# Two conditioned layers with attention and a selective scan

A Trainium2 kernel in raw Bass, and a series of changes to it. Each change is traced through the code, then its result is given.

The kernel handles eight batches in three stages: `setup` prepares conditioning vectors, `attend` runs the attention work, and `mix` runs a convolution, a selective scan and the output projections. `attend` and `mix` each give every engine its own instruction stream with a hardware loop over `b`, and pass intermediate results through DRAM tensors such as `x1_d`, `xm_d` and `attn_d`. TensorE fills PSUM banks that VectorE and ScalarE drain, while gpsimd forms one of the scan's two inputs and the sync queue moves data. Counting semaphores order everything: most wait targets in the loops are a per-batch total times `b` plus a position within the batch. On VectorE, `Link` counts completions on a semaphore of its own so that dependent steps on that one engine stay ordered.

## The inputs

The reference program's inputs, by name, type and shape:

~~~text
x: float32 [8, 512, 512]
cond_2048: float32 [8, 1024]
mask_BxS_ik0: int32 [8, 512]
L0_cond_norm_scale: float32 [512]
L0_cond_norm_bias: float32 [512]
L0_cond_Wq: float32 [512, 512]
L0_cond_bq: float32 [512]
L0_cond_Wk: float32 [512, 512]
L0_cond_bk: float32 [512]
L0_cond_Wv: float32 [512, 512]
L0_cond_bv: float32 [512]
L0_cond_film_emb_W: float32 [1024, 1024]
L0_cond_film_emb_b: float32 [1024]
L0_cond_film_norm_scale: float32 [512]
L0_cond_film_norm_bias: float32 [512]
L0_cond_film_out_W: float32 [512, 512]
L0_cond_film_out_b: float32 [512]
L1_cond_ln1_g: float32 [512]
L1_cond_ln1_b: float32 [512]
L1_cond_Wqkv: float32 [512, 1536]
L1_cond_bqkv: float32 [1536]
L1_cond_Wproj: float32 [512, 512]
L1_cond_bproj: float32 [512]
L1_cond_W_ada: float32 [1024, 1536]
L1_cond_b_ada: float32 [1536]
L1_cond_W_in: float32 [512, 2048]
L1_cond_W_conv: float32 [1024, 1, 4]
L1_cond_b_conv: float32 [1024]
L1_cond_W_x: float32 [1024, 96]
L1_cond_W_dt: float32 [64, 1024]
L1_cond_b_dt: float32 [1024]
L1_cond_A_log: float32 [1024, 16]
L1_cond_D_param: float32 [1024]
L1_cond_W_out: float32 [1024, 512]
L1_cond_ln2_g: float32 [1024]
L1_cond_ln2_b: float32 [1024]
L1_cond_W_full: float32 [1024, 512]
L1_cond_b_full: float32 [512]
~~~

## The kernel

This version passes the check below. Parts that the changes do not touch are left out, as marked.

~~~python
from contextlib import ExitStack
import numpy as np
import concourse.bass as bass
from concourse import mybir
ALU = mybir.AluOpType
ACT = mybir.ActivationFunctionType
F32 = mybir.dt.float32
I32 = mybir.dt.int32
AX = mybir.AxisListType.X
P = 128
B, T, D, E = 8, 512, 512, 1024
TT, DC, EC = T // P, D // P, E // P
H0, DH0 = 16, 32
H1, DH1 = 8, 64
DI, N, RANK, TAPS = 1024, 16, 64, 4
IC = DI // P
QUAD = 4
XD = RANK + 2 * N
EPS = 1e-5
MASKED = -float(2 ** 100)
SOFTPLUS_LINEAR = 30.0
VECTORS = [
    ("L0_cond_norm_scale", 0, DC), ("L0_cond_norm_bias", 0, DC), ("L0_cond_bk", 0, DC),
    ("L0_cond_film_norm_scale", 0, DC), ("L0_cond_film_norm_bias", 0, DC),
    ("L1_cond_ln1_g", 0, DC), ("L1_cond_ln1_b", 0, DC), ("L1_cond_bqkv", 0, 2 * DC),
    ("L1_cond_b_conv", 0, IC), ("L1_cond_b_dt", 0, IC), ("L1_cond_D_param", 0, IC),
    ("L1_cond_ln2_g", 0, 2 * DC), ("L1_cond_ln2_b", 0, 2 * DC),
]
COL, NCOL = {}, 0
# ... lines 30 to 33 left out
NCUR = VALID + TT
class Link:
    def __init__(self, eng, sem, per):
        self.eng, self.sem, self.per = eng, sem, per
    def begin(self, b):
        self.base, self.n = b * self.per, 0
# ... lines 40 to 43 left out
    def end(self):
        assert self.n == self.per, (self.n, self.per)
def build(nc, a, out):
    ctx = ExitStack()
    with ctx:
        def sem(name, c=ctx):
            return c.enter_context(nc.semaphore(name))
        def sb(name, shape, dt=F32, c=ctx):
            return c.enter_context(nc.sbuf_tensor(name, shape, dt))
        x1_d = nc.dram_tensor("x1_d", (B, T, D), F32, kind="Internal").ap()
        xm_d = nc.dram_tensor("xm_d", (B, P, DC, T), F32, kind="Internal").ap()
        attn_d = nc.dram_tensor("attn_d", (B, T, D), F32, kind="Internal").ap()
        gate_d = nc.dram_tensor("gate_d", (B, D), F32, kind="Internal").ap()
        b_d = nc.dram_tensor("b_d", (B, N, T), F32, kind="Internal").ap()
        bank = [ctx.enter_context(nc.psum_tensor(f"bank{i}", [P, 512], F32)) for i in range(8)]
# ... lines 59 to 64 left out
        def col(name, c):
            return cols[:, COL[name] + c:COL[name] + c + 1]
# ... lines 67 to 69 left out
def setup(nc, a, bank, ident, cols, bq8, aneg, convw, per_batch, gate_d):
    ctx = ExitStack()
    with ctx:
        def sem(name):
            return ctx.enter_context(nc.semaphore(name))
        def sb(name, shape, dt=F32):
            return ctx.enter_context(nc.sbuf_tensor(name, shape, dt))
# ... lines 77 to 99 left out
            def _(sp):
                sp.dma_start(cond[:], a["cond_2048"]).then_inc(cond_in, 16)
                for name, first, n in VECTORS:
                    src = a[name][first:first + n * P].rearrange("(c p) -> c p", p=P)
                    sp.dma_start(vecrows[COL[name]:COL[name] + n, :], src).then_inc(vec_in, 16)
                sp.dma_start(maskrows[:], a["mask_BxS_ik0"].rearrange("b (t p) -> (b t) p", p=P)).then_inc(mask_in, 16)
                sp.dma_start(wfilm[:], a["L0_cond_film_emb_W"].rearrange("(c p) n -> p c n", p=P)).then_inc(film_in, 16)
                sp.dma_start(film_bias[:], a["L0_cond_film_emb_b"].rearrange("(o n) -> o n", o=1).to_broadcast([B, 2 * D])).then_inc(film_in, 16)
                sp.wait_ge(rows_done, 5)
                sp.dma_start(gate_d, ada[:, 2 * D:3 * D]).then_inc(gate_out, 16)
                sp.wait_ge(gate_out, 16)
            @block.gpsimd
            def _(pool):
                nc.gpsimd.memset(zeros[:], 0.0).then_inc(zeroed, 1)
                pool.wait_ge(zeroed, 1)
                nc.gpsimd.affine_select(out=ident[:], in_=zeros[:], compare_op=ALU.not_equal, fill=1.0, base=0,
                                        pattern=[[-1, P]], channel_multiplier=1).then_inc(ident_done, 1)
            @block.scalar
            def _(act):
                act.dma_start(aneg[:], a["L1_cond_A_log"].rearrange("(c p) n -> p c n", p=P)).then_inc(par_in, 16)
                act.dma_start(convw[:], a["L1_cond_W_conv"].rearrange("(c p) o k -> p c (o k)", p=P)).then_inc(par_in, 16)
                act.dma_start(wada[:], a["L1_cond_W_ada"].rearrange("(c p) n -> p c n", p=P)).then_inc(ada_in, 16)
                act.dma_start(ada_bias[:], a["L1_cond_b_ada"].rearrange("(o n) -> o n", o=1).to_broadcast([B, 3 * D])).then_inc(ada_in, 16)
                act.wait_ge(cond_in, 16)
                nc.scalar.activation(scond[:], cond[:], ACT.Silu).then_inc(silu_done, 1)
                act.wait_ge(par_in, 32)
                nc.scalar.activation(aneg[:], aneg[:], ACT.Exp).then_inc(a_exp, 1)
            @block.tensor
            def _(pe):
                pe.wait_ge(ident_done, 1)
                pe.wait_ge(vec_in, 16 * len(VECTORS))
                nc.tensor.transpose(bank[0][:, 0:NCOL], vecrows[0:NCOL, :], ident[0:NCOL, 0:NCOL]).then_inc(turned, 1)
                pe.wait_ge(valid_done, 1)
                nc.tensor.transpose(bank[1][:, 0:B * TT], validrows[:], ident[0:B * TT, 0:B * TT]).then_inc(turned, 1)
                pe.wait_ge(silu_done, 1)
                for c in range(EC):
                    last = nc.tensor.transpose(bank[2][:, c * B:(c + 1) * B], scond[:, c * P:(c + 1) * P], ident[0:B, 0:B])
                last.then_inc(turned, 1)
                pe.wait_ge(condT_done, 1)
                for w, arrived, first, n in ((wfilm, film_in, 3, 2), (wada, ada_in, 5, 3)):
                    pe.wait_ge(arrived, 32)
                    for j in range(n):
                        for c in range(EC):
                            last = nc.tensor.matmul(bank[first + j][0:B, :], condT[:, c, :], w[:, c, j * D:(j + 1) * D],
                                                    start=(c == 0), stop=(c == EC - 1))
                        last.then_inc(cond_mm, 1)
                pe.wait_ge(rows_done, 5)
                for i in range(4 * DC):
                    src = film if i < 2 * DC else ada
                    j = i % (2 * DC)
                    last = nc.tensor.transpose(bank[0][:, i * B:(i + 1) * B], src[:, j * P:(j + 1) * P], ident[0:B, 0:B])
                last.then_inc(rows_turned, 1)
            @block.vector
            def _(dve):
                link = Link(dve, own, 100)
                link.begin(0)
                dve.wait_ge(mask_in, 16)
                nc.vector.tensor_scalar(validrows[:], maskrows[:], 1.0, None, ALU.not_equal).then_inc(valid_done, 1)
                dve.wait_ge(turned, 1)
                link(nc.vector.tensor_copy(cols[:], bank[0][:, 0:NCOL]))
                i = COL["L1_cond_bqkv"]
                nc.vector.tensor_scalar(bq8[:], cols[:, i:i + DC], DH1 ** -0.5, None, ALU.mult)
                dve.wait_ge(turned, 2)
                nc.vector.tensor_copy(per_batch[:, :, VALID:VALID + TT], bank[1][:, 0:B * TT].rearrange("p (b t) -> p b t", t=TT))
                dve.wait_ge(turned, 3)
                nc.vector.tensor_copy(condT[:], bank[2][:, 0:EC * B].rearrange("p (c b) -> p c b", b=B)).then_inc(condT_done, 1)
                dve.wait_ge(a_exp, 1)
                nc.vector.tensor_scalar(aneg[:], aneg[:], -1.0, None, ALU.mult)
                for j in range(5):
                    rows, bias, k = (film, film_bias, j) if j < 2 else (ada, ada_bias, j - 2)
                    dve.wait_ge(film_in if j < 2 else ada_in, 32)
                    dve.wait_ge(cond_mm, j + 1)
                    nc.vector.tensor_tensor(rows[:, k * D:(k + 1) * D], bank[3 + j][0:B, :], bias[:, k * D:(k + 1) * D],
                                            ALU.add).then_inc(rows_done, 1)
                dve.wait_ge(rows_turned, 1)
                t = bank[0][:, 0:4 * DC * B].rearrange("p (k c b) -> p k c b", k=4, b=B)
                for i, (g, bb, sc, sh, at_a, at_b) in enumerate((
                        ("L0_cond_film_norm_scale", "L0_cond_film_norm_bias", 0, 1, FILM_A, FILM_B),
                        ("L1_cond_ln1_g", "L1_cond_ln1_b", 3, 2, LN1_A, LN1_B))):
                    link(nc.vector.tensor_scalar(scale1[:, i], t[:, sc], 1.0, None, ALU.add))
                    for at, v in ((at_a, g), (at_b, bb)):
                        for c in range(DC):
                            last = nc.vector.tensor_scalar(per_batch[:, :, at + c], scale1[:, i, c, :],
                                                           cols[:, COL[v] + c:COL[v] + c + 1], None, ALU.mult)
                    link(last)
                    dst = per_batch[:, :, at_b:at_b + DC].rearrange("p b c -> p c b")
                    link(nc.vector.tensor_tensor(dst, dst, t[:, sh], ALU.add))
def attend(nc, a, bank, ident, cols, col, bq8, per_batch, x1_d, xm_d, attn_d):
    ctx = ExitStack()
    with ctx:
        def sem(name):
            return ctx.enter_context(nc.semaphore(name))
        def sb(name, shape, dt=F32):
            return ctx.enter_context(nc.sbuf_tensor(name, shape, dt))
        W = {}
# ... lines 195 to 199 left out
        X = sb("X", [P, TT, D])
        H = sb("H", [P, TT, D])
        NT = sb("NT", [P, DC, T])
        KT = sb("KT", [P, DC, T])
        Q = sb("Q", [P, TT, D])
        QT = sb("QT", [P, DC, T])
        V = sb("V", [P, TT, D])
        ATT = sb("ATT", [P, DC, P])
# ... lines 208 to 214 left out
        XM = sb("XM", [P, DC, T])
        Q2, K2 = sb("Q2", [P, DC, T]), sb("K2", [P, DC, T])
        V2 = sb("V2", [P, TT, D])
        PR = sb("PR", [P, 2, TT, T])
        PT = sb("PT", [P, TT, T])
        nsmax, rsum = sb("nsmax", [P, 2, TT]), sb("rsum", [P, H1, TT])
        rrec = sb("rrec", [P, H1, TT])
        stats = sb("stats", [P, TT, 6])
        mv, rs, rt = sb("mv", [P, TT, 2]), sb("rs", [P, TT]), sb("rt", [P, TT])
        veps, spare = sb("veps", [P, TT]), sb("spare", [P, 1])
        w_in = sem("w_in"); bias_in = sem("bias_in")
        x_in, mask_in = sem("x_in"), sem("mk_in")
        blocks_zero, blocks_done = sem("blocks_zero"), sem("blocks_done")
        cur_done, xb_done = sem("cur_done"), sem("xb_done")
        ln_var, ln_ln, ln_r0 = sem("ln_var"), sem("ln_ln"), sem("ln_r0")
        xhat, yhat, x1hat = sem("xhat"), sem("yhat"), sem("x1hat")
# ... lines 231 to 244 left out
        O_V, O_PV, O_P = 0, 4, 12
        t1_bank, m1_bank, t2_bank, sc_bank, pt_bank, o_bank = bank[0], bank[1:3], bank[3], bank[4:6], bank[6], bank[7]
        with nc.Block() as block:
            @block.sync
            def _(sp):
                for name in ("Wk", "Wq", "Wv", "film_out_W"):
                    sp.dma_start(W[name][:], a["L0_cond_" + name].rearrange("(c p) n -> p c n", p=P)).then_inc(w_in, 16)
                sp.dma_start(wqkv[:], a["L1_cond_Wqkv"].rearrange("(c p) n -> p c n", p=P)).then_inc(w_in, 16)
                sp.dma_start(wproj[:], a["L1_cond_Wproj"].rearrange("(c p) n -> p c n", p=P)).then_inc(w_in, 16)
                with sp.Fori(0, B) as b:
                    stored, normed = sp.to_reg(b * 16), sp.to_reg(b * TT)
                    sp.wait_ge(x1_out, stored)
                    sp.wait_ge(x1hat, normed)
                    sp.dma_start(X[:], a["x"][b].rearrange("(t p) d -> p t d", p=P)).then_inc(x_in, 16)
                    sp.wait_ge(mbias_done, b)
                    sp.dma_start(mask[:], a["mask_BxS_ik0"][bass.ds(b, 1), :].to_broadcast([P, T])).then_inc(mask_in, 16)
                    sp.wait_ge(m1_done, b * M1 + M1)
                    sp.dma_start(x1_d[b].rearrange("(t p) d -> p t d", p=P), X[:]).then_inc(x1_out, 16)
                    sp.wait_ge(t2_done, b * T2 + T2_X + DC)
                    sp.dma_start(xm_d[b], XM[:]).then_inc(xm_out, 16)
                    sp.wait_ge(o_done, b * O + O)
                    sp.dma_start(attn_d[b].rearrange("(t p) d -> p t d", p=P), H2[:]).then_inc(attn_out, 16)
                sp.wait_ge(x1_out, B * 16)
                sp.wait_ge(xm_out, B * 16)
                sp.wait_ge(attn_out, B * 16)
            @block.gpsimd
            def _(pool):
                nc.gpsimd.memset(blocks[:], 0.0).then_inc(blocks_zero, 1)
                pool.wait_ge(blocks_zero, 1)
                for g in range(P // DH0):
                    s = slice(g * DH0, (g + 1) * DH0)
                    nc.gpsimd.memset(blocks[s, :, s], 1.0).then_inc(blocks_done, 1)
                pool.wait_ge(blocks_done, P // DH0)
                pool.wait_ge(bias_in, 5 * 16)
                with pool.Fori(0, B) as b:
                    pool.wait_ge(t2_done, b * T2)
                    nc.gpsimd.tensor_copy(cur[:], per_batch[:, b, :]).then_inc(cur_done, 1)
                    for t in range(TT):
                        pool.wait_ge(xhat, b * TT + t + 1)
                        nc.gpsimd.tensor_tensor(X[:, t, :], X[:, t, :], bias["film"][:], ALU.add).then_inc(xb_done, 1)
            @block.scalar
            def _(act):
                for k, (name, first) in {"q": ("L0_cond_bq", 0), "v": ("L0_cond_bv", 0), "film": ("L0_cond_film_out_b", 0),
                                         "v1": ("L1_cond_bqkv", 2 * D), "proj": ("L1_cond_bproj", 0)}.items():
                    src = a[name][first:first + D].rearrange("(o n) -> o n", o=1).to_broadcast([P, D])
                    act.dma_start(bias[k][:], src).then_inc(bias_in, 16)
                def inv_std(b, i):
                    act.wait_ge(ln_var, b * 3 + i + 1)
                    nc.scalar.activation(rt[:], veps[:], ACT.Ln).then_inc(ln_ln, 1)
                    act.wait_ge(ln_ln, b * 3 + i + 1)
                    nc.scalar.activation(rs[:], rt[:], ACT.Exp, scale=-0.5).then_inc(ln_r0, 1)
                with act.Fori(0, B) as b:
                    inv_std(b, 0)
# ... lines 298 to 331 left out
                    for h in range(H1):
                        for t in range(TT):
# ... lines 334 to 336 left out
                            nc.scalar.activation(PR[:, h % 2, t, :], sc_bank[t % 2][:], ACT.Exp, bias=nsmax[:, h % 2, t:t + 1],
                                                 accum_out=rsum[:, h, t:t + 1]).then_inc(pexp, 1)
                    act.wait_ge(xm_out, b * 16 + 16)
                    for c in range(DC):
                        act.wait_ge(t2_full, b * T2 + T2_O + c + 1)
                        nc.scalar.activation(XM[:, c, :], t2_bank[:], ACT.Identity).then_inc(t2_done, 1)
            @block.vector
            def _(dve):
                link = Link(dve, own, 3 * 5 + TT + 2 + H1)
                def norm(b, i, src, dst, ready):
                    for t in range(TT):
                        last = nc.vector.bn_stats(stats[:, t, :], src[:, t, :])
                    link(last)
                    nc.vector.memset(spare[:], 0.0)
                    for t in range(TT):
                        last = nc.vector.bn_aggr(mv[:, t, :], stats[:, t, :])
                    link(last)
                    nc.vector.tensor_scalar(veps[:], mv[:, :, 1], EPS, None, ALU.add).then_inc(ln_var, 1)
                    dve.wait_ge(ln_r0, b * 3 + i + 1)
                    link(nc.vector.tensor_tensor(rt[:], rs[:], rs[:], ALU.mult))
                    link(nc.vector.scalar_tensor_tensor(out=rt[:], in0=rt[:], scalar=-0.5, in1=veps[:], op0=ALU.mult, op1=ALU.mult))
                    link(nc.vector.scalar_tensor_tensor(out=rs[:], in0=rt[:], scalar=1.5, in1=rs[:], op0=ALU.add, op1=ALU.mult))
                    for t in range(TT):
                        nc.vector.tensor_scalar(dst[:, t, :], src[:, t, :], mv[:, t, 0:1], rs[:, t:t + 1],
                                                ALU.subtract, ALU.mult).then_inc(ready, 1)
                dve.wait_ge(bias_in, 5 * 16)
                dve.wait_ge(blocks_done, P // DH0)
                with dve.Fori(0, B) as b:
                    link.begin(b)
# ... lines 366 to 400 left out
                    for t in range(TT):
                        dve.wait_ge(m1_full, b * M1 + M1_Y + t + 1)
                        nc.vector.tensor_tensor(Q[:, t, :].rearrange("p (h d) -> p h d", d=DH0),
                                                m1_bank[t % 2][:].rearrange("p (h d) -> p h d", d=DH0),
                                                qr[:, t, :].unsqueeze(2).to_broadcast([P, H0, DH0]), ALU.mult).then_inc(m1_done, 1)
                    dve.wait_ge(m1_done, b * M1 + M1_Y + TT)
                    norm(b, 1, Q, H, yhat)
                    dve.wait_ge(xb_done, b * TT + TT)
                    for t in range(TT):
                        dve.wait_ge(m1_full, b * M1 + M1_F + t + 1)
                        nc.vector.tensor_tensor(X[:, t, :], m1_bank[t % 2][:], X[:, t, :], ALU.add).then_inc(m1_done, 1)
                    dve.wait_ge(m1_done, b * M1 + M1)
                    dve.wait_ge(attn_out, b * 16)
                    norm(b, 2, X, H2, x1hat)
                    for t in range(TT):
                        dve.wait_ge(o_full, b * O + O_V + t + 1)
                        nc.vector.tensor_tensor(V2[:, t, :], o_bank[:], bias["v1"][:], ALU.add).then_inc(o_done, 1)
                    def score_max(h, t):
                        dve.wait_ge(sc_full, b * SC + h * TT + t + 1)
                        nc.vector.tensor_reduce(nsmax[:, h % 2, t:t + 1], sc_bank[t % 2][:], AX, ALU.max, negate=True).then_inc(smax, 1)
                    def head_out(h):
                        dve.wait_ge(pexp, b * SC + (h + 1) * TT)
                        link(nc.vector.reciprocal(rrec[:, h, :], rsum[:, h, :]))
                        dve.wait_ge(o_full, b * O + O_PV + h + 1)
                        nc.vector.tensor_tensor(H2[:, :, h * DH1:(h + 1) * DH1],
                                                o_bank[:, 0:TT * DH1].rearrange("p (t d) -> p t d", d=DH1),
                                                rrec[:, h, :].unsqueeze(2).to_broadcast([P, TT, DH1]), ALU.mult).then_inc(o_done, 1)
                    for t in range(TT):
                        score_max(0, t)
                    dve.wait_ge(t2_full, b * T2 + T2_X + DC)
                    for h in range(H1):
                        for t in range(TT):
                            if h + 1 < H1:
# ... lines 434 to 442 left out
                    for t in range(TT):
                        dve.wait_ge(o_full, b * O + O_P + t + 1)
                        nc.vector.tensor_tensor(H2[:, t, :], o_bank[:], bias["proj"][:], ALU.add).then_inc(o_done, 1)
                    link.end()
            @block.tensor
# ... lines 448 to 459 left out
                    def m1_free(i):
                        pe.wait_ge(m1_done, b * M1 + max(i - 1, 0))
# ... lines 462 to 555 left out
def mix(nc, a, out, bank, ident, col, aneg, convw, x1_d, xm_d, attn_d, gate_d, b_d):
    ctx = ExitStack()
    with ctx:
        def sem(name):
            return ctx.enter_context(nc.semaphore(name))
        def sb(name, shape, dt=F32):
            return ctx.enter_context(nc.sbuf_tensor(name, shape, dt))
# ... lines 563 to 569 left out
        XM = sb("XM2", [P, DC * T])
        U = sb("U", [P, IC, T])
        DEL = sb("DEL", [P, IC * T])
        DU = sb("DU", [P, IC, T])
        brep = sb("brep", [P, 2, T])
        dA = sb("dA", [P, 2, QUAD, T])
        HS = sb("HS", [P, 2, QUAD, T])
        acc = sb("acc", [P, TT, DI])
        conv = sb("conv", [P, 2, T])
        tmp = sb("tmp", [P, 2, T])
        xdbl = sb("xdbl", [XD, T])
        C = sb("C", [P, TT, N])
        stats = sb("stats2", [P, TT, 2, 6])
        mv, rs, rt, veps = sb("mv2", [P, TT, 2]), sb("rs2", [P, TT]), sb("rt2", [P, TT]), sb("veps2", [P, TT])
        spare = sb("spare2", [P, 1])
        xm = XM[:].rearrange("p (c t) -> p c t", t=T)
        x1 = XM[:].rearrange("p (t d) -> p t d", d=D)
        delta = DEL[:].rearrange("p (c t) -> p c t", t=T)
        comb = DEL[:].rearrange("p (t d) -> p t d", d=2 * D)
        win_in, w_in, gate_in = sem("win_in"), sem("w2_in"), sem("gate_in")
        xm_in, x1_in, attn_in = sem("xm_in"), sem("x1_in"), sem("attn_in")
        brep_in = [sem("brep_in0"), sem("brep_in1")]
        b_out, out_done = sem("b_out"), sem("out_done")
        fv_full, fv_done = sem("fv_full"), sem("fv_done")
        fa_full, fa_done = sem("fa_full"), sem("fa_done")
        conv0, u_done = sem("conv0"), sem("u_done")
        sp_in, sp_mid, sp_out, du_done = sem("sp_in"), sem("sp_mid"), sem("sp_out"), sem("du_done")
        acc_zero = sem("acc_zero")
        dA_done, dA_free, dbu_done = sem("dA_done"), sem("dA_free"), sem("dbu_done")
        yt_full, acc_done = sem("yt_full"), sem("acc_done")
        g_done = sem("g_done")
        ln_var, ln_ln, ln_r0, chat = sem("ln2_var"), sem("ln2_ln"), sem("ln2_r0"), sem("chat")
        silu_done, out_ready = sem("silu2_done"), sem("out_ready")
        own = sem("mix_dve")
        FV, FA = 34, 16
        FV_XR, FV_XD, FV_C, FV_DT, FV_Y, FV_O, FV_F = 0, 8, 9, 10, 18, 26, 30
        FA_Z, FA_C = 0, 8
        UNITS = N * IC // QUAD
        BODY = 4
        TURNS = UNITS // BODY
        y_bank, fv_bank, fa_bank = bank[0:4], bank[4:6], bank[6:8]
        with nc.Block() as block:
            @block.sync
            def _(sp):
                sp.dma_start(w_io[:], a["L1_cond_W_in"].rearrange("(c p) n -> p c n", p=P)).then_inc(win_in, 16)
                sp.dma_start(w_x[:], a["L1_cond_W_x"].rearrange("(c p) n -> p c n", p=P)).then_inc(w_in, 16)
                sp.dma_start(w_dt[:], a["L1_cond_W_dt"]).then_inc(w_in, 16)
                with sp.Fori(0, B) as b:
                    sp.wait_ge(out_ready, b * TT)
                    sp.dma_start(XM[:], xm_d[b].rearrange("p c t -> p (c t)")).then_inc(xm_in, 16)
                    sp.dma_start(gate[:], gate_d[bass.ds(b, 1), :].to_broadcast([P, D])).then_inc(gate_in, 16)
                    sp.wait_ge(fv_done, b * FV + FV_XD + 1)
                    sp.dma_start(b_d[b], xdbl[RANK:RANK + N, :]).then_inc(b_out, 16)
                    def load_b(n, slot, turn):
                        sp.dma_start(brep[:, slot, :], b_d[b, bass.ds(n, 1), :].to_broadcast([P, T])).then_inc(brep_in[slot], 16)
                    stored, used = sp.to_reg(b * 16 + 16), sp.to_reg(b * UNITS)
                    sp.wait_ge(b_out, stored)
                    sp.wait_ge(dbu_done, used)
                    for slot in range(2):
                        load_b(slot, slot, 0)
                    with sp.Fori(0, TURNS - 1) as m:
                        for slot in range(2):
                            sp.wait_ge(dbu_done, b * UNITS + m * BODY + 2 * slot + 2)
                            load_b(m * 2 + (2 + slot), slot, m + 1)
                    sp.wait_ge(fa_full, b * FA + FA_Z + IC)
                    sp.dma_start(x1, x1_d[b].rearrange("(t p) d -> p t d", p=P)).then_inc(x1_in, 16)
                    scaled, products = sp.to_reg((b + 1) * UNITS), sp.to_reg((b + 1) * IC)
                    sp.wait_ge(dA_done, scaled)
                    sp.wait_ge(du_done, products)
                    sp.dma_start(comb[:, :, D:2 * D], attn_d[b].rearrange("(t p) d -> p t d", p=P)).then_inc(attn_in, 16)
                    sp.wait_ge(out_ready, (b + 1) * TT)
                    sp.dma_start(out[b].rearrange("(t p) d -> p t d", p=P), acc[:, :, 0:D]).then_inc(out_done, 16)
                sp.wait_ge(out_done, B * 16)
            @block.gpsimd
            def _(pool):
                with pool.Fori(0, B) as b:
                    with pool.Fori(0, TURNS) as m:
                        for i in range(BODY):
                            slot, q = i // 2, i % 2
                            u = b * UNITS + m * BODY + i
                            pool.wait_ge(yt_full, u * TT)
                            if i < 2:
                                pool.wait_ge(du_done, (b + 1) * IC)
                            if q == 0:
                                pool.wait_ge(brep_in[slot], (b * TURNS + m) * 16 + 16)
                            nc.gpsimd.tensor_tensor(HS[:, q], DU[:, q * QUAD:(q + 1) * QUAD, :],
                                                    brep[:, slot, :].unsqueeze(1).to_broadcast([P, QUAD, T]),
                                                    ALU.mult).then_inc(dbu_done, 1)
            @block.scalar
            def _(act):
                act.dma_start(w_out[:], a["L1_cond_W_out"].rearrange("(c p) n -> p c n", p=P)).then_inc(w_in, 16)
                act.dma_start(w_full[:], a["L1_cond_W_full"].rearrange("(c p) n -> p c n", p=P)).then_inc(w_in, 16)
                act.dma_start(bias_full[:], a["L1_cond_b_full"].rearrange("(o n) -> o n", o=1).to_broadcast([P, D])).then_inc(w_in, 16)
                with act.Fori(0, B) as b:
                    for c in range(IC):
                        act.wait_ge(fv_full, b * FV + FV_XR + c + 1)
                        act.wait_ge(u_done, b * IC + max(c - 1, 0))
                        nc.scalar.activation(conv[:, c % 2, :], fv_bank[c % 2][:], ACT.Identity, scale=convw[:, c, TAPS - 1:TAPS],
                                             bias=col("L1_cond_b_conv", c)).then_inc(conv0, 1)
                        if c >= 1:
                            act.wait_ge(fv_done, b * FV + FV_XR + c)
                            nc.scalar.activation(U[:, c - 1, :], conv[:, (c - 1) % 2, :], ACT.Silu).then_inc(u_done, 1)
                    act.wait_ge(fv_done, b * FV + FV_XR + IC)
                    nc.scalar.activation(U[:, IC - 1, :], conv[:, (IC - 1) % 2, :], ACT.Silu).then_inc(u_done, 1)
                    for c in range(IC):
                        act.wait_ge(sp_in, b * IC + c + 1)
                        nc.scalar.activation(tmp[:, c % 2, :], tmp[:, c % 2, :], ACT.Exp).then_inc(sp_mid, 1)
                        act.wait_ge(sp_mid, b * IC + c + 1)
                        nc.scalar.activation(tmp[:, c % 2, :], tmp[:, c % 2, :], ACT.Ln, bias=1.0).then_inc(sp_out, 1)
                    act.wait_ge(du_done, (b + 1) * IC)
                    with act.Fori(0, TURNS) as m:
                        for i in range(BODY):
                            q, n = i % 2, m * 2 + i // 2
                            act.wait_ge(dA_free, b * UNITS + m * BODY + i + 1)
                            for j in range(QUAD):
                                c = q * QUAD + j
                                last = nc.scalar.activation(dA[:, q, j, 1:T], delta[:, c, 1:T], ACT.Exp,
                                                            scale=aneg[:, c, bass.ds(n, 1)])
                            last.then_inc(dA_done, 1)
                    for c in range(IC):
                        act.wait_ge(fa_full, b * FA + FA_Z + c + 1)
                        act.wait_ge(g_done, b * IC + max(c - 1, 0))
                        nc.scalar.activation(tmp[:, c % 2, :], fa_bank[c % 2][:], ACT.Silu).then_inc(fa_done, 1)
                    act.wait_ge(ln_var, b + 1)
                    nc.scalar.activation(rt[:], veps[:], ACT.Ln).then_inc(ln_ln, 1)
                    act.wait_ge(ln_ln, b + 1)
                    nc.scalar.activation(rs[:], rt[:], ACT.Exp, scale=-0.5).then_inc(ln_r0, 1)
                    for c in range(2 * DC):
                        act.wait_ge(fa_full, b * FA + FA_C + c + 1)
                        nc.scalar.activation(DU[:, c, :], fa_bank[c % 2][:], ACT.Identity, scale=col("L1_cond_ln2_g", c),
                                             bias=col("L1_cond_ln2_b", c)).then_inc(fa_done, 1)
                    for t in range(TT):
                        act.wait_ge(fv_done, b * FV + FV_F + t + 1)
                        nc.scalar.activation(acc[:, t, 0:D], acc[:, t, 0:D], ACT.Silu).then_inc(silu_done, 1)
            @block.vector
            def _(dve):
                link = Link(dve, own, 2 * IC + 5 + TT)
                for q in range(2):
                    nc.vector.memset(dA[:, q, :, 0:1], 0.0).then_inc(dA_free, 1)
                dve.wait_ge(w_in, 5 * 16)
                with dve.Fori(0, B) as b:
                    link.begin(b)
                    for c in range(IC):
                        dve.wait_ge(conv0, b * IC + c + 1)
                        for k in range(TAPS - 1):
# ... lines 715 to 718 left out
                            if k < TAPS - 2:
                                link(last)
                        last.then_inc(fv_done, 1)
                    dve.wait_ge(fv_full, b * FV + FV_XD + 1)
                    dve.wait_ge(b_out, b * 16)
                    nc.vector.tensor_copy(xdbl[:], fv_bank[0][0:XD, :]).then_inc(fv_done, 1)
                    dve.wait_ge(fv_full, b * FV + FV_C + 1)
                    nc.vector.tensor_copy(C[:], fv_bank[1][:, 0:TT * XD].rearrange("p (t x) -> p t x", x=XD)[:, :, RANK + N:XD]).then_inc(fv_done, 1)
                    def delta_in(c):
                        dve.wait_ge(fv_full, b * FV + FV_DT + c + 1)
                        nc.vector.tensor_scalar(tmp[:, c % 2, :], fv_bank[c % 2][:], col("L1_cond_b_dt", c), SOFTPLUS_LINEAR,
                                                ALU.add, ALU.min).then_inc(sp_in, 1)
                    def delta_out(c):
                        dve.wait_ge(sp_out, b * IC + c + 1)
                        nc.vector.scalar_tensor_tensor(out=delta[:, c, :], in0=fv_bank[c % 2][:], scalar=col("L1_cond_b_dt", c),
                                                       in1=tmp[:, c % 2, :], op0=ALU.add, op1=ALU.max).then_inc(fv_done, 1)
                        dve.wait_ge(fv_done, b * FV + FV_DT + c + 1)
                        nc.vector.tensor_tensor(DU[:, c, :], delta[:, c, :], U[:, c, :], ALU.mult).then_inc(du_done, 1)
                    for c in range(IC):
                        delta_in(c)
                        if c >= 1:
                            delta_out(c - 1)
                    delta_out(IC - 1)
                    def scan(u, q):
                        dve.wait_ge(dA_done, u + 1)
                        dve.wait_ge(dbu_done, u + 1)
                        h = HS[:, q].rearrange("p j t -> p (j t)")
                        nc.vector.tensor_tensor_scan(h, dA[:, q].rearrange("p j t -> p (j t)"), h, 0.0,
                                                     ALU.mult, ALU.add).then_inc(dA_free, 1)
                    def add(u, n, q):
                        for t in range(TT):
                            dve.wait_ge(yt_full, u * TT + (TT + t + 1))
                            y = acc[:, t, q * QUAD * P:(q + 1) * QUAD * P]
                            nc.vector.scalar_tensor_tensor(out=y, in0=y_bank[t][:], scalar=C[:, t, bass.ds(n, 1)], in1=y,
                                                           op0=ALU.mult, op1=ALU.add).then_inc(acc_done, 1)
                    def turn(m, last):
                        for i in range(BODY):
                            u = b * UNITS + m * BODY + i
                            if not (last and i == BODY - 1):
                                scan(u + 1, (i + 1) % 2)
                            add(u, m * 2 + i // 2, i % 2)
                    dve.wait_ge(out_done, b * 16)
                    nc.vector.memset(acc[:], 0.0).then_inc(acc_zero, 1)
                    dve.wait_ge(acc_zero, b + 1)
                    scan(b * UNITS, 0)
                    with dve.Fori(0, TURNS - 1) as m:
                        turn(m, False)
                    turn(TURNS - 1, True)
                    for c in range(IC):
                        dve.wait_ge(fv_full, b * FV + FV_Y + c + 1)
                        nc.vector.scalar_tensor_tensor(out=U[:, c, :], in0=U[:, c, :], scalar=col("L1_cond_D_param", c),
                                                       in1=fv_bank[c % 2][:], op0=ALU.mult, op1=ALU.add).then_inc(fv_done, 1)
                        dve.wait_ge(fv_done, b * FV + FV_Y + c + 1)
                        dve.wait_ge(fa_done, b * FA + FA_Z + c + 1)
                        nc.vector.tensor_tensor(U[:, c, :], U[:, c, :], tmp[:, c % 2, :], ALU.mult).then_inc(g_done, 1)
                    dve.wait_ge(attn_in, b * 16 + 16)
                    for t in range(TT):
                        dve.wait_ge(fv_full, b * FV + FV_O + t + 1)
                        nc.vector.tensor_copy(comb[:, t, 0:D], fv_bank[t % 2][:]).then_inc(fv_done, 1)
                    dve.wait_ge(fv_done, b * FV + FV_O + TT)
                    for t in range(TT):
                        for s in range(2):
                            last = nc.vector.bn_stats(stats[:, t, s, :], comb[:, t, s * D:(s + 1) * D])
                    link(last)
                    nc.vector.memset(spare[:], 0.0)
                    for t in range(TT):
                        last = nc.vector.bn_aggr(mv[:, t, :], stats[:, t].rearrange("p s k -> p (s k)"))
                    link(last)
                    nc.vector.tensor_scalar(veps[:], mv[:, :, 1], EPS, None, ALU.add).then_inc(ln_var, 1)
                    dve.wait_ge(ln_r0, b + 1)
                    link(nc.vector.tensor_tensor(rt[:], rs[:], rs[:], ALU.mult))
                    link(nc.vector.scalar_tensor_tensor(out=rt[:], in0=rt[:], scalar=-0.5, in1=veps[:], op0=ALU.mult, op1=ALU.mult))
                    link(nc.vector.scalar_tensor_tensor(out=rs[:], in0=rt[:], scalar=1.5, in1=rs[:], op0=ALU.add, op1=ALU.mult))
                    for t in range(TT):
                        nc.vector.tensor_scalar(comb[:, t, :], comb[:, t, :], mv[:, t, 0:1], rs[:, t:t + 1],
                                                ALU.subtract, ALU.mult).then_inc(chat, 1)
                    for t in range(TT):
                        dve.wait_ge(fv_full, b * FV + FV_F + t + 1)
                        nc.vector.tensor_tensor(acc[:, t, 0:D], fv_bank[t % 2][:], bias_full[:], ALU.add).then_inc(fv_done, 1)
                    dve.wait_ge(gate_in, b * 16 + 16)
                    dve.wait_ge(x1_in, b * 16 + 16)
# ... lines 800 to 805 left out
            def _(pe):
                pe.sem_inc(yt_full, TT)
                pe.wait_ge(win_in, 16)
                pe.wait_ge(w_in, 5 * 16)
                with pe.Fori(0, B) as b:
                    def fv_free(i):
                        pe.wait_ge(fv_done, b * FV + max(i - 1, 0))
                    def fa_free(i):
                        pe.wait_ge(fa_done, b * FA + max(i - 1, 0))
                    def product(dst, lhs, rhs, chunks):
                        for c in range(chunks):
                            last = nc.tensor.matmul(dst, lhs(c), rhs(c), start=(c == 0), stop=(c == chunks - 1))
                        return last
                    pe.wait_ge(xm_in, b * 16 + 16)
                    for c in range(IC):
                        fv_free(FV_XR + c)
                        product(fv_bank[c % 2][:], lambda k: w_io[:, k, c * P:(c + 1) * P], lambda k: xm[:, k, :], DC).then_inc(fv_full, 1)
                    pe.wait_ge(u_done, (b + 1) * IC)
                    fv_free(FV_XD)
                    product(fv_bank[0][0:XD, :], lambda k: w_x[:, k, :], lambda k: U[:, k, :], IC).then_inc(fv_full, 1)
                    pe.wait_ge(fv_done, b * FV + FV_XD + 1)
                    for t in range(TT):
                        last = nc.tensor.transpose(fv_bank[1][:, t * XD:(t + 1) * XD], xdbl[:, t * P:(t + 1) * P], ident[0:XD, 0:XD])
                    last.then_inc(fv_full, 1)
                    for c in range(IC):
                        fv_free(FV_DT + c)
                        nc.tensor.matmul(fv_bank[c % 2][:], w_dt[:, c * P:(c + 1) * P], xdbl[0:RANK, :], start=True, stop=True).then_inc(fv_full, 1)
                    with pe.Fori(0, TURNS) as m:
                        for i in range(BODY):
                            q, u = i % 2, b * UNITS + m * BODY + i
                            pe.wait_ge(dA_free, u + 3)
                            pe.wait_ge(acc_done, u * TT)
                            for t in range(TT):
                                for j in range(QUAD):
                                    last = nc.tensor.transpose(y_bank[t][:, j * P:(j + 1) * P], HS[:, q, j, t * P:(t + 1) * P], ident[:])
                                last.then_inc(yt_full, 1)
                    for c in range(IC):
                        fa_free(FA_Z + c)
                        product(fa_bank[c % 2][:], lambda k: w_io[:, k, DI + c * P:DI + (c + 1) * P], lambda k: xm[:, k, :], DC).then_inc(fa_full, 1)
                        pe.wait_ge(acc_done, (b + 1) * UNITS * TT)
                        fv_free(FV_Y + c)
                        for t in range(TT):
                            last = nc.tensor.transpose(fv_bank[c % 2][:, t * P:(t + 1) * P], acc[:, t, c * P:(c + 1) * P], ident[:])
                        last.then_inc(fv_full, 1)
                    pe.wait_ge(g_done, (b + 1) * IC)
                    for t in range(TT):
                        fv_free(FV_O + t)
                        product(fv_bank[t % 2][:], lambda k: U[:, k, t * P:(t + 1) * P], lambda k: w_out[:, k, :], IC).then_inc(fv_full, 1)
                    pe.wait_ge(chat, (b + 1) * TT)
                    for c in range(2 * DC):
                        fa_free(FA_C + c)
                        for t in range(TT):
                            last = nc.tensor.transpose(fa_bank[c % 2][:, t * P:(t + 1) * P], comb[:, t, c * P:(c + 1) * P], ident[:])
                        last.then_inc(fa_full, 1)
                    pe.wait_ge(fa_done, (b + 1) * FA)
                    for t in range(TT):
                        fv_free(FV_F + t)
                        product(fv_bank[t % 2][:], lambda k: DU[:, k, t * P:(t + 1) * P], lambda k: w_full[:, k, :], 2 * DC).then_inc(fv_full, 1)
_INS = ["x", "cond_2048", "mask_BxS_ik0"] + ["L0_cond_" + k for k in (
# ... lines 865 to 867 left out
def kernel(**inputs):
# ... lines 869 to 874 left out
    for name in _INS:
        v = _np.ascontiguousarray(inputs[name])
        arrays[f"in_{name}"] = v
        aps[name] = nc.dram_tensor(f"in_{name}", v.shape, _mybir.dt.from_np(v.dtype), kind="ExternalInput").ap()
    out = nc.dram_tensor("out", (B, T, D), F32, kind="ExternalOutput").ap()
# ... lines 880 to 883 left out
~~~

## The check

Each version is built for the chip and then run in the instruction-level simulator with its race detector on. The run must end, and the outputs must be finite and agree with the reference within bounds. A version can fail by a data race (a PSUM bank conflict among them), a semaphore race, a deadlock, NaN or inf, wrong values, a read of memory that it has not written, or a refusal by the build. The simulator fills memory that was never written with NaN and refuses most reads of bytes that still belong to an earlier tile.

## Change 1, to the kernel above

~~~diff
--- before.py
+++ after.py
@@ -663,7 +663,6 @@
                 with act.Fori(0, B) as b:
                     for c in range(IC):
                         act.wait_ge(fv_full, b * FV + FV_XR + c + 1)
-                        act.wait_ge(u_done, b * IC + max(c - 1, 0))
                         nc.scalar.activation(conv[:, c % 2, :], fv_bank[c % 2][:], ACT.Identity, scale=convw[:, c, TAPS - 1:TAPS],
                                              bias=col("L1_cond_b_conv", c)).then_inc(conv0, 1)
                         if c >= 1:
~~~

The change removes the scalar engine's wait on `u_done` before each `ACT.Identity` activation that writes `conv` in `mix`. Two things are to be checked: whether the earlier `ACT.Silu` read of the same `conv` slot is ordered before the new write by the scalar queue alone, and whether the vector engine's tap accesses to that slot are ordered before it by the remaining `fv_done` waits.

From chunk 2 on, `ACT.Identity` for chunk `c` writes `conv[:, c % 2, :]`, last read by the `ACT.Silu` of chunk c - 2, issued directly ahead of it. At c = 2 in batch 0, Silu 0 reads slot 0 and Identity 2 writes slot 0. The wait left between them asks for `fv_full` at 3, which TensorE reaches once `fv_free(2)` has seen `fv_done` at 1. Silu 0 itself starts on that same count of 1, so `fv_full` at 3 proves nothing about its end, which is counted in `u_done`. The queue is first in, first out, but the Trainium skill ("ScalarE: Activation LUTs") states that back-to-back ACTIVATEs overlap, so issue order does not show the read finished. This place breaks.

The vector taps on slot 0 end with `last.then_inc(fv_done, 1)`. Silu 0 waited for that count earlier in the same queue, and `fv_free(2)` asked for it too, so the taps are ordered before Identity 2. The scalar read is not, and `conv` is overwritten against an unordered reader.

Verdict: it fails with a data race.

Result: the version failed with a data race.

~~~text
RaceCondition: Single-core race (core 0)
WRITE(conv) without proper synchronization with prior op READ(conv) which is Activation instruction #609, but this WRITE is only synchronized with Activation instructions through #607.
Prior Instruction I-2311 : ACT Activation wait:S[fv_done]>=R[Activation_tmp_2302] out=[dt.float32@U_set:[[4096, 128], [1, 512]]] in=[dt.float32@conv_set:[[1024, 128], [1, 512]], 0, 1, 0] func=ActivationFunctionType.Silu  update:S[u_done]++1
Current Instruction I-2315 : ACT Activation wait:S[fv_full]>=R[Activation_tmp_2312] out=[dt.float32@conv_set:[[1024, 128], [1, 512]]] in=[dt.float32@bank4_set:[[512, 128], [1, 512]], dt.float32@cols_set+38:[[76, 128], [1, 1]], dt.float32@convw_set+11:[[32, 128], [1, 1]], 0] func=ActivationFunctionType.Identity  update:S[conv0]++1
  Fi
~~~

## Change 2, to the kernel above

~~~diff
--- before.py
+++ after.py
@@ -347,7 +347,6 @@
                     for t in range(TT):
                         last = nc.vector.bn_stats(stats[:, t, :], src[:, t, :])
                     link(last)
-                    nc.vector.memset(spare[:], 0.0)
                     for t in range(TT):
                         last = nc.vector.bn_aggr(mv[:, t, :], stats[:, t, :])
                     link(last)
~~~

The change removes the memset of `spare` that stood between the `bn_stats` and `bn_aggr` loops of `norm` in `attend`. Two things are to be checked: whether `link(last)` alone makes all TT writes of `stats` complete before the first `bn_aggr` reads them, and whether no other instruction or semaphore count relies on `spare` or on its memset.

`Link(dve, own, ...)` ties the vector engine to the semaphore `own` and counts from `b * self.per`. The steps on `rt` show what a call gives: `rt` is written inside `link` and read by the very next vector instruction, a same-engine read that needs the writer's completion. In `norm`, `link(last)` takes the fourth `bn_stats`, the last of TT = 4 in one first-in, first-out queue, and stands before the first `bn_aggr`. The memset was a separate instruction after that call, so its removal leaves the wait between the writes of `stats` and their reads. The first place holds.

The memset wrote the constant 0.0 into `spare` and carried no `then_inc`. The steps of `norm` take `src`, `stats`, `mv`, `veps`, `rt`, `rs` and `dst` as operands, not `spare`, and its allocation stays. `norm` still makes five `link` calls, so three norms give the 15 in `3 * 5 + TT + 2 + H1` = 29 that `link.end()` asserts. Data and counts are unaffected.

Verdict: it passes the check.

Result: the version passed the check.

## Change 3, to the kernel above

~~~diff
--- before.py
+++ after.py
@@ -18,7 +18,6 @@
 XD = RANK + 2 * N
 EPS = 1e-5
 MASKED = -float(2 ** 100)
-SOFTPLUS_LINEAR = 30.0
 VECTORS = [
     ("L0_cond_norm_scale", 0, DC), ("L0_cond_norm_bias", 0, DC), ("L0_cond_bk", 0, DC),
     ("L0_cond_film_norm_scale", 0, DC), ("L0_cond_film_norm_bias", 0, DC),
@@ -577,6 +576,7 @@
         acc = sb("acc", [P, TT, DI])
         conv = sb("conv", [P, 2, T])
         tmp = sb("tmp", [P, 2, T])
+        w1, lnw = sb("w1", [P, 2, T]), sb("lnw", [P, 2, T])
         xdbl = sb("xdbl", [XD, T])
         C = sb("C", [P, TT, N])
         stats = sb("stats2", [P, TT, 2, 6])
@@ -593,7 +593,7 @@
         fv_full, fv_done = sem("fv_full"), sem("fv_done")
         fa_full, fa_done = sem("fa_full"), sem("fa_done")
         conv0, u_done = sem("conv0"), sem("u_done")
-        sp_in, sp_mid, sp_out, du_done = sem("sp_in"), sem("sp_mid"), sem("sp_out"), sem("du_done")
+        sp_abs, sp_exp, sp_w, sp_ln, du_done = sem("sp_abs"), sem("sp_exp"), sem("sp_w"), sem("sp_ln"), sem("du_done")
         acc_zero = sem("acc_zero")
         dA_done, dA_free, dbu_done = sem("dA_done"), sem("dA_free"), sem("dbu_done")
         yt_full, acc_done = sem("yt_full"), sem("acc_done")
@@ -672,10 +672,16 @@
                     act.wait_ge(fv_done, b * FV + FV_XR + IC)
                     nc.scalar.activation(U[:, IC - 1, :], conv[:, (IC - 1) % 2, :], ACT.Silu).then_inc(u_done, 1)
                     for c in range(IC):
-                        act.wait_ge(sp_in, b * IC + c + 1)
-                        nc.scalar.activation(tmp[:, c % 2, :], tmp[:, c % 2, :], ACT.Exp).then_inc(sp_mid, 1)
-                        act.wait_ge(sp_mid, b * IC + c + 1)
-                        nc.scalar.activation(tmp[:, c % 2, :], tmp[:, c % 2, :], ACT.Ln, bias=1.0).then_inc(sp_out, 1)
+                        s = c % 2
+                        act.wait_ge(fv_full, b * FV + FV_DT + c + 1)
+                        act.wait_ge(du_done, b * IC + max(c - 1, 0))
+                        nc.scalar.activation(tmp[:, s, :], fv_bank[s][:], ACT.Abs, bias=col("L1_cond_b_dt", c)).then_inc(sp_abs, 1)
+                        nc.scalar.activation(conv[:, s, :], fv_bank[s][:], ACT.Relu, bias=col("L1_cond_b_dt", c)).then_inc(fv_done, 1)
+                        act.wait_ge(sp_abs, b * IC + c + 1)
+                        nc.scalar.activation(tmp[:, s, :], tmp[:, s, :], ACT.Exp, scale=-1.0).then_inc(sp_exp, 1)
+                        act.wait_ge(sp_exp, b * IC + c + 1)
+                        nc.scalar.activation(w1[:, s, :], tmp[:, s, :], ACT.Identity, bias=1.0).then_inc(sp_w, 1)
+                        nc.scalar.activation(lnw[:, s, :], tmp[:, s, :], ACT.Ln, bias=1.0).then_inc(sp_ln, 1)
                     act.wait_ge(du_done, (b + 1) * IC)
                     with act.Fori(0, TURNS) as m:
                         for i in range(BODY):
@@ -703,7 +709,7 @@
                         nc.scalar.activation(acc[:, t, 0:D], acc[:, t, 0:D], ACT.Silu).then_inc(silu_done, 1)
             @block.vector
             def _(dve):
-                link = Link(dve, own, 2 * IC + 5 + TT)
+                link = Link(dve, own, 5 * IC + 5 + TT)
                 for q in range(2):
                     nc.vector.memset(dA[:, q, :, 0:1], 0.0).then_inc(dA_free, 1)
                 dve.wait_ge(w_in, 5 * 16)
@@ -724,21 +730,16 @@
                     nc.vector.tensor_copy(xdbl[:], fv_bank[0][0:XD, :]).then_inc(fv_done, 1)
                     dve.wait_ge(fv_full, b * FV + FV_C + 1)
                     nc.vector.tensor_copy(C[:], fv_bank[1][:, 0:TT * XD].rearrange("p (t x) -> p t x", x=XD)[:, :, RANK + N:XD]).then_inc(fv_done, 1)
-                    def delta_in(c):
-                        dve.wait_ge(fv_full, b * FV + FV_DT + c + 1)
-                        nc.vector.tensor_scalar(tmp[:, c % 2, :], fv_bank[c % 2][:], col("L1_cond_b_dt", c), SOFTPLUS_LINEAR,
-                                                ALU.add, ALU.min).then_inc(sp_in, 1)
-                    def delta_out(c):
-                        dve.wait_ge(sp_out, b * IC + c + 1)
-                        nc.vector.scalar_tensor_tensor(out=delta[:, c, :], in0=fv_bank[c % 2][:], scalar=col("L1_cond_b_dt", c),
-                                                       in1=tmp[:, c % 2, :], op0=ALU.add, op1=ALU.max).then_inc(fv_done, 1)
+                    for c in range(IC):
+                        s = c % 2
+                        dve.wait_ge(sp_w, b * IC + c + 1)
+                        link(nc.vector.scalar_tensor_tensor(out=w1[:, s, :], in0=w1[:, s, :], scalar=1.0, in1=tmp[:, s, :],
+                                                            op0=ALU.subtract, op1=ALU.subtract))
+                        dve.wait_ge(sp_ln, b * IC + c + 1)
+                        link(nc.vector.tensor_tensor(lnw[:, s, :], lnw[:, s, :], w1[:, s, :], ALU.subtract))
                         dve.wait_ge(fv_done, b * FV + FV_DT + c + 1)
+                        link(nc.vector.tensor_tensor(delta[:, c, :], lnw[:, s, :], conv[:, s, :], ALU.add))
                         nc.vector.tensor_tensor(DU[:, c, :], delta[:, c, :], U[:, c, :], ALU.mult).then_inc(du_done, 1)
-                    for c in range(IC):
-                        delta_in(c)
-                        if c >= 1:
-                            delta_out(c - 1)
-                    delta_out(IC - 1)
                     def scan(u, q):
                         dve.wait_ge(dA_done, u + 1)
                         dve.wait_ge(dbu_done, u + 1)
~~~

The change recomputes softplus from `ACT.Abs`, `ACT.Relu`, `ACT.Exp` and `ACT.Ln` with a correction on the vector engine, adding `w1` and `lnw` and moving an `fv_done` increment to the scalar engine. Two things are to be checked: whether `fv_done` counts still prove each `fv_bank` read finished, the copy to `C` included, and whether `du_done` protects every reused `tmp`, `conv`, `w1` and `lnw` slot.

In each batch VectorE raises `fv_done` by 8 for the taps, to 9 for `xdbl` and to 10 for the copy to `C`, which reads `fv_bank[1]`. The next increments now come from ScalarE's `ACT.Relu`. In batch 0, TensorE's delta product for c = 0 goes to `fv_bank[0]` after `fv_free(FV_DT)` asks for 9, so it does not need the copy to `C`. Relu 0 follows that product on `fv_full` at 11 and adds one. If the copy is still running, the count goes from 9 to 10 by Relu 0. The product for c = 1 waits for 10, passes, and overwrites `fv_bank[1]` under the copy. Two unordered engines can meet one target, so the count no longer proves the copy finished. This place breaks.

ScalarE starts chunk `c` after `du_done` at `b * IC + max(c - 1, 0)`, which from c = 2 on includes chunk c - 2, the slot's last user. Its `DU` product comes after the linked steps on `w1`, `lnw` and `delta`, so `tmp`, `conv`, `w1` and `lnw` are free. The failure is on `fv_done`.

Verdict: it fails with a semaphore race.

Result: the version failed with a semaphore race.

~~~text
SemaphoreRace: Activation (I-2377) increments semaphore 165:fv_done from 10 to 11 and is not ordered after PE (I-3505)'s wait for it >= 10, which can be met by DVE (I-2824) (incremented it to 10) and also by this update: on hardware the wait may pass after either.
~~~

## Change 4, to the kernel above

~~~diff
--- before.py
+++ after.py
@@ -218,7 +218,7 @@
         PR = sb("PR", [P, 2, TT, T])
         PT = sb("PT", [P, TT, T])
         nsmax, rsum = sb("nsmax", [P, 2, TT]), sb("rsum", [P, H1, TT])
-        rrec = sb("rrec", [P, H1, TT])
+        rrec = sb("rrec", [P, TT])
         stats = sb("stats", [P, TT, 6])
         mv, rs, rt = sb("mv", [P, TT, 2]), sb("rs", [P, TT]), sb("rt", [P, TT])
         veps, spare = sb("veps", [P, TT]), sb("spare", [P, 1])
@@ -420,11 +420,11 @@
                         nc.vector.tensor_reduce(nsmax[:, h % 2, t:t + 1], sc_bank[t % 2][:], AX, ALU.max, negate=True).then_inc(smax, 1)
                     def head_out(h):
                         dve.wait_ge(pexp, b * SC + (h + 1) * TT)
-                        link(nc.vector.reciprocal(rrec[:, h, :], rsum[:, h, :]))
+                        link(nc.vector.reciprocal(rrec[:], rsum[:, h, :]))
                         dve.wait_ge(o_full, b * O + O_PV + h + 1)
                         nc.vector.tensor_tensor(H2[:, :, h * DH1:(h + 1) * DH1],
                                                 o_bank[:, 0:TT * DH1].rearrange("p (t d) -> p t d", d=DH1),
-                                                rrec[:, h, :].unsqueeze(2).to_broadcast([P, TT, DH1]), ALU.mult).then_inc(o_done, 1)
+                                                rrec[:].unsqueeze(2).to_broadcast([P, TT, DH1]), ALU.mult).then_inc(o_done, 1)
                     for t in range(TT):
                         score_max(0, t)
                     dve.wait_ge(t2_full, b * T2 + T2_X + DC)
@@ -663,7 +663,6 @@
                 with act.Fori(0, B) as b:
                     for c in range(IC):
                         act.wait_ge(fv_full, b * FV + FV_XR + c + 1)
-                        act.wait_ge(u_done, b * IC + max(c - 1, 0))
                         nc.scalar.activation(conv[:, c % 2, :], fv_bank[c % 2][:], ACT.Identity, scale=convw[:, c, TAPS - 1:TAPS],
                                              bias=col("L1_cond_b_conv", c)).then_inc(conv0, 1)
                         if c >= 1:
~~~

The change shrinks `rrec` to a single `[P, TT]` buffer shared by all heads and removes the scalar engine's `u_done` wait before it writes `conv`. Two things are to be checked: whether the `reciprocal` in `head_out` overwrites `rrec` only after the previous head's multiply has read it, and whether each `conv` slot's earlier readers finish before `ACT.Identity` writes it again.

`head_out` writes the one `rrec` with `reciprocal`, then multiplies by it into `H2` and adds one to `o_done`. Take heads 6 and 7. The multiply of head 6 reads `rrec` over TT * DH1 = 256 elements per partition. `head_out(7)` opens with a wait for `pexp` at `b * SC` + 32. `pexp` counts `ACT.Exp`, which takes `sc_bank` and `nsmax` and gives `PR` and `rsum`, so it can be full while that multiply runs. `link` orders each `reciprocal` before its own multiply, not after the previous one. The Trainium skill ("VectorE: DVE Perf Modes") says the flush between Vector instructions is no data-visibility fence, so queue order does not settle it. The rewrite of `rrec` is unordered against the read.

The second place is also a fault. Identity 2 writes `conv` slot 0 directly behind Silu 0, whose end is counted in `u_done`, while `fv_full` at 3 rests on `fv_done` at 1. It lies in `mix`, the stage after `attend`, so `rrec` is met first.

Verdict: it fails with a data race.

Result: the version failed with a data race.

~~~text
RaceCondition: Single-core race (core 0)
WRITE(rrec) without proper synchronization with prior op READ(rrec) which is DVE instruction #205, but this WRITE is only synchronized with DVE instructions through #204.
Prior Instruction I-1175 : DVE TensorTensor wait:S[o_full]>=R[DVE_tmp_1158] out=[dt.float32@H2_set+384:[[2048, 128], [512, 4], [1, 64]]] in=[dt.float32@bank7_set:[[512, 128], [1, 256]], dt.float32@rrec_set:[[4, 128], [1, 4], [0, 64]]] op=AluOpType.mult  update:S[o_done]++1
Current Instruction I-1177 : DVE Reciprocal wait:S[pexp]>=R[DVE_tmp_1145] out=[dt.float32@rrec_set:[[4, 128], [1, 4]]] in=[dt.float32@rsum_set+28:[[32, 128], [1, 4]]]  update:S[attend_dve]++1
~~~
